# A change to a kernel

A Trainium2 kernel in raw Bass. Each change is traced through the code before it is run; then its result is given, and at the end why.

## The inputs

The reference program's inputs, by name, type and shape:

~~~text
x: float32 [16, 64, 64, 128]
L0_conv_wf0: float32 [128, 128]
L0_conv_uf0: float32 [128, 128]
L0_conv_bf0: float32 [128]
L0_conv_wf1: float32 [128, 128]
L0_conv_uf1: float32 [128, 128]
L0_conv_bf1: float32 [128]
L0_conv_wi: float32 [128, 128]
L0_conv_ui: float32 [128, 128]
L0_conv_bi: float32 [128]
L0_conv_wo: float32 [128, 128]
L0_conv_uo: float32 [128, 128]
L0_conv_bo: float32 [128]
L0_conv_wc: float32 [128, 128]
L0_conv_uc: float32 [128, 128]
L0_conv_bc: float32 [128]
L1_attn_gamma: float32 [128]
L1_attn_beta: float32 [128]
L1_attn_w_qkv: float32 [128, 384]
L1_attn_w_out: float32 [128, 128]
L1_attn_b_out: float32 [128]
L1_attn_conv_w: float32 [8, 1, 33, 1]
L1_ffn_W: float32 [128, 128]
L1_ffn_V: float32 [128, 128]
L1_ffn_gamma: float32 [128]
L1_ffn_beta: float32 [128]
~~~

## The kernel

This version passes the check below. Parts that the changes do not touch are left out, as marked.

~~~python
from contextlib import ExitStack
import concourse.bass as bass
from concourse import mybir
F32 = mybir.dt.float32
BF16 = mybir.dt.bfloat16
ALU = mybir.AluOpType
ACT = mybir.ActivationFunctionType
AX = mybir.AxisListType
P = 128
B = 16
G = 64
C = 128
# ... lines 13 to 42 left out
def group_norm_phase(nc, x, skew):
    with ExitStack() as ctx:
# ... lines 45 to 54 left out
        spread = m.sb("gn_spread", [P, 1])
# ... lines 56 to 117 left out
        def _(pe):
# ... lines 119 to 122 left out
            def spread_of_groups(k):
                pe.wait_ge(s_vec, VS * k + 4)
                nc.tensor.matmul(group[:, 0:1], avg[:, :], spread[:, :], start=True, stop=True).then_inc(s_group, 1)
# ... lines 126 to 156 left out
        def _(dve):
# ... lines 158 to 161 left out
            def centre(k):
# ... lines 163 to 167 left out
                nc.vector.scalar_tensor_tensor(out=spread[:, :], in0=dev[:, :], scalar=dev[:, 0:1], in1=mv[:, 1:2],
# ... lines 169 to 197 left out
def rows_of(pair):
    first = max(0, (pair * 2 * WIN - PERIOD * (SETS - 1) - G + 1) // (2 * WIN) * (2 * WIN))
    last = min(G, (pair + 1) * 2 * WIN)
# ... lines 201 to 210 left out
HEADS, DH, LM = 8, 16, 64
SEG = TOK // LM
PAIRS_H = HEADS // 2
# ... lines 214 to 237 left out
QUAD = 32
PIECE = 16 * SLOT
class Lead:
# ... lines 241 to 265 left out
    def fill_constants(self, pool, R):
# ... lines 267 to 277 left out
        for g in range(PAIRS_H):
            pool.wait_ge(s["sel"], g + 1)
            pool.memset(self.sel[QUAD * g:QUAD * g + 1, :], 1.0).then_inc(s["sel"], 1)
# ... lines 281 to 288 left out
def lstm_phase(nc, sems, spent, R, A, skew, hidden, weights, biases, x, wqkv, gamma, beta):
# ... lines 290 to 292 left out
    with ExitStack() as ctx:
# ... lines 294 to 307 left out
        lanes = [slice(LPC * c, LPC * c + LPC) for c in range(CHAINS)]
# ... lines 309 to 326 left out
        def sizes(like, u):
# ... lines 328 to 331 left out
            return slice(r0, r1), slice(r0 + 1, r1 + 1)
        def streamed(t):
            r0, r1 = joint_rows(t)
            r0, r1 = (r0, max(r1, LEAST)) if t < SPLIT0 else (min(r0, G - LEAST), r1)
            return slice(r0, r1), slice(r0 + 1, r1 + 1)
        def folded(rows):
            return slice(rows.start % HALF, rows.start % HALF + rows.stop - rows.start)
# ... lines 339 to 435 left out
        def _(pe):
# ... lines 437 to 472 left out
            def joint(p):
                for u in range(2 * WIN):
# ... lines 475 to 478 left out
                    bank = wide[t % 2]
# ... lines 480 to 488 left out
                    for g in range(5):
                        mm = nc.tensor.matmul(bank[g][:, :, at], w[W[g]][:, :], xw[q][:, :, k, rows],
# ... lines 491 to 500 left out
                    nc.tensor.matmul(bank[0][:, :, at], w[U[0]][:, :], up, start=False, stop=True, skip_group_check=True)
                    nc.tensor.matmul(bank[1][:, :, at], w[U[1]][:, :], left, start=False, stop=True,
# ... lines 503 to 505 left out
                    for g in (2, 3, 4):
                        mm = nc.tensor.matmul(bank[g][:, :, at], w[U[g]][:, :], hsum[:, :, rows],
# ... lines 508 to 643 left out
def landmark_phase(nc, sems, R, A, s_st, x, hidden, xnt, tokens, vals):
    with ExitStack() as ctx:
# ... lines 646 to 657 left out
        k_lp = [m.sb(f"a_k_lp{k}", [C, GT * P], BF16) for k in range(3)]
# ... lines 659 to 666 left out
        qbd_lp = m.sb("a_qbd_lp", [C, HEADS * LM], BF16)
# ... lines 668 to 677 left out
        S = [m.ps(f"a_s{g}", [P, 512]) for g in range(PAIRS_H)]
        turn = m.ps("a_turn", [P, GT, P])
        proj = m.ps("a_proj", [P, 512])
        L = m.ps("a_l", [P, 512])
# ... lines 682 to 689 left out
        NL = PAIRS_H * NG
        SLOTS = {2: (0, 6), 3: (6, 12), 4: (12, 18), 5: (18, 23), 6: (23, 28), 7: (28, 32)}
# ... lines 692 to 694 left out
        def spread(c):
            first, end = SLOTS[c]
            four = first + (1 if end - first == PAIRS_H + 2 else 0) + PAIRS_H
            return first, four, end
# ... lines 699 to 712 left out
        def before(p, c, k=1):
# ... lines 714 to 765 left out
        def _(pool):
            pool.memset(v[0][:, :], 1.0).then_inc(s["const"], 1)
            def norm(i, c):
                n = nth(i, c) - 1
                mean = mv[c % 2][:, :, 0]
                var = mv[c % 2][:, :, 1].unsqueeze(1).broadcast_to([P, 2, GT])
                wait(pool, "bn", n + 1)
                pool.tensor_tensor(vare[:, :, :], var, coef[:, :, :], ALU.mult).then_inc(s["pow"], 1)
                pool.wait_ge(s["pow"], 6 * n + 1)
                pool.tensor_tensor(vare[:, :, :], vare[:, :, :], plus[:, :, :], ALU.add).then_inc(s["pow"], 1)
                wait(pool, "xt", n)
                pool.tensor_tensor(xn[:, :, :], t[c % 2][:, :, :], mv[c % 2][:, :, 0:1].broadcast_to([P, GT, C]), ALU.subtract
                                   ).then_inc(s["pow"], 1)
                pool.wait_ge(s["pow"], 6 * n + 3)
                pool.tensor_tensor(r[:, :, :], vare[:, :, :], half[:, :, :], ALU.pow).then_inc(s["pow"], 1)
                pool.wait_ge(s["pow"], 6 * n + 4)
                pool.tensor_tensor(xn[:, :, :], xn[:, :, :], r[:, 1, :].unsqueeze(2).broadcast_to([P, GT, C]), ALU.mult
                                   ).then_inc(s["xn"], 1)
                tiles = slice(GT * c, GT * c + GT)
                pool.tensor_tensor(R.gain[:, bass.ds(i, 1), tiles], r[:, 0:1, :], one[:, :].unsqueeze(2).broadcast_to([P, 1, GT]),
                                   ALU.add).then_inc(s["pow"], 1)
                pool.tensor_tensor(R.loss[:, bass.ds(i, 1), tiles], r[:, 0:1, :], mean.unsqueeze(1), ALU.mult
                                   ).then_inc(s["pow"], 1)
            def round_keys(i, j, q):
                wait(pool, "kc", nth(i, j))
                wait(pool, "lp", NL * i + PAIRS_H * (j - 2) if j >= 3 else NL * i)
                pool.tensor_tensor(k_lp[j % 3][:, :], kT[q][:, 512 * j:512 * j + 512], one[:, :].broadcast_to([C, 512]), ALU.mult
                                   ).then_inc(s["rk"], 1)
            def clear_second_values():
                for c in range(CHAINS):
                    for q in range(2):
                        pool.wait_ge(s_st[c][q], 16 * PAIRS)
                pool.memset(v[1][:, :], 1.0).then_inc(s["const"], 1)
            def slot(p, c, q):
                if valid(p):
                    norm(p, c)
                if p == 0 and c == GT:
                    clear_second_values()
                if valid(p - 1):
                    for j in ROUNDED.get(c, ()):
                        round_keys(p - 1, j, 1 - q)
            each_period(pool, slot)
        @block.tensor
        def _(pe):
            pe.wait_ge(s["const"], CONST)
            pe.wait_ge(s["sel"], SEL)
            pe.wait_ge(s["w"], 48)
            def turn_hidden(i, c):
                wait(pe, "hc", nth(i, c))
                if nth(i, c) == 2:
                    wait(pe, "add", 1)
                wait(pe, "xnT", nth(i, c) - 2)
                for k in range(GT):
                    mt = nc.tensor.transpose(turn[:, k, :], hrow[c % 2][:, P * k:P * k + P], R.ident[:, :])
                mt.then_inc(s["ht"], 1)
            def turn_normed(i, c):
                wait(pe, "xn", nth(i, c))
                wait(pe, "add", min(nth(i, c) + 1, NG * B))
                for k in range(GT):
                    mt = nc.tensor.transpose(turn[:, k, :], xn[:, k, :], R.ident[:, :])
                mt.then_inc(s["xt"], 1)
            def keys(i, c):
                wait(pe, "xnT", nth(i, c))
                wait(pe, "valc", nth(i, c) - 1)
                nc.tensor.matmul(proj[:, :], w[:, C:2 * C], xnT[c % 4][:, :], start=True, stop=True).then_inc(s["km"], 1)
            def values(i, c):
                wait(pe, "kc", nth(i, c))
                for k in range(GT):
                    mt = nc.tensor.matmul(proj[:, P * k:P * k + P], xnT[c % 4][:, P * k:P * k + P], w[:, 2 * C:3 * C],
                                          start=True, stop=True)
                mt.then_inc(s["vm"], 1)
            def landmarks(i):
                wait(pe, "xm", nth(i, NG - 1))
                wait(pe, "ctx", CTX * (i - 1))
                nc.tensor.matmul(L[:, 0:LM], w[:, 0:C], xm[:, :], start=True, stop=True)
                nc.tensor.matmul(L[:, LM:2 * LM], w[:, C:2 * C], xm[:, :], start=True, stop=True).then_inc(s["lm"], 1)
            def landmark_scores(i, q):
                wait(pe, "set", SET * i + 4)
                for g in range(PAIRS_H):
                    mt = nc.tensor.matmul(L[:, P + LM * g:P + LM * g + LM], qbd[q][:, P * g:P * g + P], kl[:, :], start=True, stop=True)
                mt.then_inc(s["lm"], 1)
            def rounded_scores(i, j, bank, free):
                if j % PAIRS_H == 0:
                    wait(pe, "rk", NG * i + j // PAIRS_H + 1)
                if j == 0:
                    wait(pe, "set", SET * i + 7)
                wait(pe, "mx", free)
                g = j % PAIRS_H
                nc.tensor.matmul(bank[:, :], qbd_lp[:, P * g:P * g + P], k_lp[j // PAIRS_H % 3][:, :], start=True, stop=True
                                 ).then_inc(s["lp"], 1)
            def turn_maxima(i):
                wait(pe, "set", SET * i + 11)
                nc.tensor.transpose(L[:, 0:P], m3[:, :], R.ident[:, :]).then_inc(s["lm"], 1)
            def scores(i, c, q):
                wait(pe, "exp", PAIRS_H * (nth(i, c) - 1))
                if c == 0:
                    wait(pe, "set", SET * (i + 1))
                if i + 1 < B and c - 1 in SLOTS:
                    wait(pe, "mx", NL * (i + 1) + spread(c - 1)[1])
                for g in range(PAIRS_H):
                    rows = slice(QUAD * g, QUAD * g + QUAD)
                    nc.tensor.matmul(S[g][:, :], sel[rows, :], m3row[q][rows, :].unsqueeze(1).broadcast_to([QUAD, GT, P]),
                                     start=True, stop=False)
                for k in range(GT):
                    at = 512 * c + P * k
                    for g in range(PAIRS_H):
                        rows = slice(QUAD * g, QUAD * g + QUAD)
                        ms = nc.tensor.matmul(S[g][:, P * k:P * k + P], kT[q][rows, at:at + P], qbd[q][rows, P * g:P * g + P],
                                              start=False, stop=k == GT - 1)
                ms.then_inc(s["s"], 1)
            def weigh(i, c, q):
                wait(pe, "exp", PAIRS_H * nth(i, c))
                if c == 0:
                    wait(pe, "ctx", CTX * (i - 1) + 1)
                for k in range(GT):
                    for h in range(2):
                        for g in range(PAIRS_H):
                            at = VROW * (GT * c + k) + (DH + 1) * (2 * g + h)
                            mw = nc.tensor.matmul(pv[QUAD * g:QUAD * g + QUAD, LM * h:LM * h + LM], v[q][:, at:at + QUAD],
                                                  p3[c % 2][g][:, P * k + LM * h:P * k + LM * h + LM],
                                                  start=c == 0 and k == 0 and h == 0, stop=c == NG - 1 and k == GT - 1,
                                                  skip_group_check=True)
                mw.then_inc(s["pvd"], 1)
            def context(i):
                wait(pe, "ctx", CTX * i + 1)
                nc.tensor.transpose(L[:, 0:P], pvs[:, :], R.ident[:, :]).then_inc(s["turnc"], 1)
            def slot(p, c, q):
                i, d = before(p, c)
                i2, d2 = before(p, c, 2)
                j, e = before(p - 2, c)
                maxima = valid(p - 1) and c in SLOTS
                if maxima:
                    first, four, end = spread(c)
                if valid(p - 2) and c:
                    scores(p - 2, c, q)
                if valid(p):
                    turn_hidden(p, c)
                if c == 0 and valid(p - 2):
                    turn_maxima(p - 2)
                if c == 1 and valid(p - 1):
                    landmarks(p - 1)
                if maxima and first < four - PAIRS_H:
                    rounded_scores(p - 1, first, L, NL * (p - 1) + first)
                if valid(i2):
                    values(i2, d2)
                if valid(j) and c == 0:
                    weigh(j, e, j % 2)
                if valid(i):
                    turn_normed(i, d)
                if c == 0 and valid(p - 2):
                    scores(p - 2, 0, q)
                if maxima:
                    if valid(p - 2):
                        wait(pe, "exp", PAIRS_H * nth(p - 2, c))
                    for g in range(PAIRS_H):
                        rounded_scores(p - 1, four - PAIRS_H + g, S[g], NL * (p - 1) + (spread(c - 1)[1] if c - 1 in SLOTS else 0))
                if valid(j) and c:
                    weigh(j, e, j % 2)
                if valid(i):
                    keys(i, d)
                if c == 0 and valid(p - 3):
                    context(p - 3)
                if maxima and four < end:
                    rounded_scores(p - 1, four, L, NL * (p - 1) + four - PAIRS_H)
                if c == 1 and valid(p - 1):
                    landmark_scores(p - 1, 1 - q)
            each_period(pe, slot)
            weigh(B - 1, NG - 1, 1)
            context(B - 1)
        @block.scalar
        def _(act):
            act.wait_ge(s["w"], 48)
            def unskew(i, c):
                if c == 0:
                    act.wait_ge(s_hid, 16 * HEAD * (i + 1))
                elif c > 1:
                    act.wait_ge(s_hid_rest[(c + 8) // 2], 16 * (i + 1))
                wait(act, "ht", nth(i, c) - 2)
                rows = GT * P // G
                start = (SLOT + 1) * rows * c + 1
                nc.scalar.activation(hrow[c % 2][:, :].rearrange("c (i j) -> c i j", j=G),
                                     strided(hid[:, start:start + 1], [[SLOT + 1, rows], [SLOT, G]]),
                                     ACT.Identity).then_inc(s["hc"], 1)
            def copy_normed(i, c):
                wait(act, "xt", nth(i, c))
                stored(act, s_stx, nth(i, c) - 4)
                wait(act, "xm", nth(i, c) - 4)
                wait(act, "vm", nth(i, c) - 4)
                nc.scalar.activation(xnT[c % 4][:, :], turn[:, :, :].rearrange("c k t -> c (k t)"), ACT.Identity,
                                     bias=bet[:, 0:1], scale=gam[:, 0:1]).then_inc(s["xnT"], 1)
            def copy_keys(i, c, q):
                wait(act, "km", nth(i, c))
                if i == 1 and c == 0:
                    act.wait_ge(s["const"], CONST + 2)
                wait(act, "s", nth(i - 2, c))
                wait(act, "rk", nth(i - 2, c))
                nc.scalar.activation(kT[q][:, 512 * c:512 * c + 512], proj[:, :], ACT.Identity).then_inc(s["kc"], 1)
            def copy_values(i, c, q):
                wait(act, "vm", nth(i, c))
                if i < 2 and c == 0:
                    act.wait_ge(s["const"], CONST + 1 + i)
                wait(act, "pvd", nth(i - 2, c))
                stored(act, s_stv, nth(i - 2, c))
                nc.scalar.activation(v[q][:, GT * VROW * c:GT * VROW * (c + 1)].rearrange("p (a d) -> p a d", d=DH + 1)[:, :, 0:DH],
                                     proj[:, :].rearrange("p (a d) -> p a d", d=DH), ACT.Identity).then_inc(s["valc"], 1)
            def exponentials(i, c):
                wait(act, "s", nth(i, c))
                wait(act, "pvd", nth(i, c) - 2)
                for g in range(PAIRS_H):
                    nc.scalar.activation(p3[c % 2][g][:, :], S[g][:, :], ACT.Exp).then_inc(s["exp"], 1)
            def slot(p, c, q):
                i, d = before(p, c)
                i2, d2 = before(p, c, 2)
                if valid(p - 2) and c:
                    exponentials(p - 2, c)
                if valid(i2):
                    copy_values(i2, d2, i2 % 2)
                if c == 2 and valid(p - 1):
                    wait(act, "set", SET * (p - 1) + 7)
                    nc.scalar.activation(e2x[:, :, :], e2[:, :, :], ACT.Exp).then_inc(s["e2"], 1)
                if valid(i):
                    copy_normed(i, d)
                if c + 1 < NG:
                    if valid(p):
                        unskew(p, c + 1)
                elif valid(p + 1):
                    unskew(p + 1, 0)
                if valid(p - 2) and c == 0:
                    exponentials(p - 2, 0)
                if valid(i):
                    copy_keys(i, d, i % 2)
            unskew(0, 0)
            each_period(act, slot)
        @block.vector
        def _(dve):
            dve.wait_ge(s["const"], CONST)
            def add_hidden(i, c):
                dve.wait_ge(s_xin[c % 4], 16 * (2 * i + c // 4 + 1))
                stored(dve, s_stt, nth(i, c) - 2)
                wait(dve, "pow", 6 * (nth(i, c) - 2))
# ... lines 1006 to 1016 left out
            def landmark_sums(i, c):
# ... lines 1018 to 1020 left out
                at = slice(512 // SEG * c, 512 // SEG * (c + 1))
                nc.vector.tensor_reduce(xm[:, at], xnT[c % 4][:, :].rearrange("c (l k) -> c l k", k=SEG), AX.X, ALU.add).then_inc(s["xm"], 1)
            def rounded_max(i, j, bank):
                c, g = j // PAIRS_H, j % PAIRS_H
                wait(dve, "lp", NL * i + j + 1)
                nc.vector.tensor_reduce(m3p[:, g, c:c + 1], bank[:, :], AX.X, ALU.max).then_inc(s["mx"], 1)
            def after(i, k):
                wait(dve, "set", SET * i + k)
            def landmarks(i, q):
                wait(dve, "lm", 3 * i + 1)
                nc.vector.tensor_scalar(ql[:, :], L[:, 0:LM], DH ** -0.5 / SEG, None, ALU.mult).then_inc(s["set"], 1)
                nc.vector.tensor_scalar(kl[:, :], L[:, LM:2 * LM], 1.0 / SEG, None, ALU.mult).then_inc(s["set"], 1)
# ... lines 1033 to 1038 left out
                nc.vector.tensor_copy(qbd_lp[:, :], qbd[q][:, :]).then_inc(s["set"], 1)
            def landmark_maxima(i):
                scores = L[:, P:P + PAIRS_H * LM].rearrange("p (g l) -> p g l", l=LM)
# ... lines 1042 to 1054 left out
            def merge_maxima(i):
                wait(dve, "mx", NL * (i + 1))
                nc.vector.tensor_reduce(m3[:, :].rearrange("p (g a) -> p g a", a=QUAD)[:, :, 0], m3p[:, :, :], AX.X, ALU.max
                                        ).then_inc(s["set"], 1)
            def score_shift(i, q):
                wait(dve, "lm", 3 * i + 3)
                nc.vector.tensor_scalar(m3row[q][:, :], L[:, 0:P], -1.0, None, ALU.mult).then_inc(s["set"], 1)
# ... lines 1062 to 1064 left out
            def context(i):
                wait(dve, "turnc", i + 1)
                split = L[:, 0:P].rearrange("p (g d) -> p g d", d=QUAD)
# ... lines 1068 to 1071 left out
            def slot(p, c, q):
                i, d = before(p, c)
                maxima = valid(p - 1) and c in SLOTS
                if maxima:
                    first, four, end = spread(c)
# ... lines 1077 to 1082 left out
                if maxima and first < four - PAIRS_H:
                    rounded_max(p - 1, first, L)
# ... lines 1085 to 1089 left out
                if maxima:
                    for g in range(PAIRS_H):
                        rounded_max(p - 1, four - PAIRS_H + g, S[g])
                if valid(i):
                    landmark_sums(i, d)
                if maxima and four < end:
                    rounded_max(p - 1, four, L)
# ... lines 1097 to 1108 left out
PCH = 8
# ... lines 1110 to 1117 left out
class Early:
    def __init__(self, m, sems):
# ... lines 1120 to 1136 left out
        self.s = {n: sems.sem("o_" + n) for n in ("w", "const", "mask", "pair", "keep", "setup")}
# ... lines 1138 to 1151 left out
def pinv_phase(nc, sems, R, E, band, xnt, tokens, vals, taps, wqkv, w_out, b_out, ffn_wT):
    with ExitStack() as ctx:
# ... lines 1154 to 1167 left out
        bank = [m.ps(f"i_bank{k}", [P, PCH, LM]) for k in range(4)]
# ... lines 1169 to 1200 left out
        chunk = [slice(PCH * c, PCH * c + PCH) for c in range(NCH)]
        quads = [slice(QCH * c, QCH * c + QCH) for c in range(NQC)]
        HEAD = [slice(0, LM), slice(LM, 2 * LM)]
# ... lines 1204 to 1242 left out
        def _(pool):
# ... lines 1244 to 1261 left out
            for g in range(PAIRS_H):
                tile = E.ind[QUAD * g:QUAD * g + QUAD, :, :]
# ... lines 1264 to 1284 left out
        def _(pe):
            pe.wait_ge(s_const, 4)
            for c in range(NCH):
                if c >= 4:
                    pe.wait_ge(s_col, c - 3)
                nc.tensor.matmul(flat(bank[c % 4][:, :, :]), halves[:, :], flat(x[:, chunk[c], :]), start=True, stop=True).then_inc(s_x, 1)
            pe.wait_ge(s_norm, 4)
            for c in range(NQC):
# ... lines 1293 to 1296 left out
                for j in range(QCH):
                    for r, side in TILES:
                        mt = nc.tensor.matmul(bank[2 * (c % 2) + r][HEAD[side], j, :], x[HEAD[r], 2 * (QCH * c + j) + side, :],
                                              eye[1.0][HEAD[r], :], start=True, stop=True)
                mt.then_inc(s_x, 1)
            for c in range(NQC):
                pe.wait_ge(s_xc, 2 * (c + 2) + 2)
                for j in range(QCH):
                    n = QCH * c + j
                    for r, side in TILES:
                        mt = nc.tensor.matmul(bank[2 * (c % 2) + r][HEAD[side], j, :], xT[HEAD[r], side, n, :], xT[HEAD[r], side, n, :],
                                              start=True, stop=True)
                mt.then_inc(s_x, 1)
            def product(k, c, left, sem):
                for j in range(QCH):
                    n = QCH * c + j
                    for r, side in TILES:
                        mt = nc.tensor.matmul(bank[2 * (c % 2) + r][HEAD[side], j, :], left(r, side, n), tm[HEAD[r], side, n, :],
# ... lines 1315 to 1362 left out
            for n in range(NP):
                for h in HEAD:
                    out = bank[n // 32][h, n % 32 // 4, DH * (n % 4):DH * (n % 4) + DH]
# ... lines 1366 to 1368 left out
        def _(act):
            for c in range(NQC):
                act.wait_ge(s_x, NCH + c + 1)
                for r in range(2):
                    nc.scalar.activation(xT[:, r, quads[c], :], bank[2 * (c % 2) + r][:, :, :], ACT.Identity).then_inc(s_xc, 1)
            act.wait_ge(s_norm, 9)
            for c in range(NQC):
                act.wait_ge(s_x, NCH + NQC + c + 1)
                for r in range(2):
                    nc.scalar.activation(pz[:, 0, r, quads[c], :], bank[2 * (c % 2) + r][:, :, :], ACT.Identity, scale=inv[:, 0:1]
                                         ).then_inc(s_xc, 1)
            for k in range(PINV_ITERS):
                low = 1 if k == PINV_ITERS - 1 else 0
                for e in range(2 * NQC):
                    act.wait_ge(s_pz, 2 * NQC * k + e + 1)
                    at = slice(QCH // 2 * e, QCH // 2 * (e + 1))
# ... lines 1385 to 1389 left out
        def _(dve):
# ... lines 1391 to 1401 left out
            for c in range(NCH):
                dve.wait_ge(s_x, c + 1)
                nc.vector.tensor_reduce(cmax[:, c:c + 1], flat(bank[c % 4][:, :, :]), AX.X, ALU.max).then_inc(s_col, 1)
# ... lines 1405 to 1409 left out
            def second_product(k, c):
                dve.wait_ge(s_q, 2 * NQC * k + DONE[0, c])
                for r in range(2):
                    nc.vector.tensor_tensor(tm[:, r, quads[c], :], both(15.0), bank[2 * (c % 2) + r][:, :, :], ALU.subtract
                                            ).then_inc(s_t2, 1)
            def last_product(k, c):
                dve.wait_ge(s_q, 2 * NQC * k + DONE[1, c])
                for r in range(2):
                    nc.vector.scalar_tensor_tensor(out=tq[:, r, quads[c], :], in0=bank[2 * (c % 2) + r][:, :, :], scalar=-0.25,
# ... lines 1419 to 1433 left out
            nc.vector.tensor_reduce(E.pair_mask[:, :, :], R.head_mask[:, :, :].rearrange("c (g a) l -> c a l g", a=2), AX.X, ALU.add
                                    ).then_inc(E.s["pair"], 1)
            for h in range(2):
                taken = R.ident[:, DH * (1 - h):P:QUAD]
# ... lines 1438 to 1441 left out
            for q in range(2):
                nc.vector.tensor_copy(c3[:, 32 * q:32 * q + 32, :].rearrange("p n d -> p (n d)"),
                                      flat(bank[q][:, :, :])).then_inc(s_z, 1)
def output_phase(nc, sems, R, E, xnt, tokens, vals, recips, t2, wx, wx_stats):
    with ExitStack() as ctx:
# ... lines 1447 to 1509 left out
        def _(sp):
# ... lines 1511 to 1525 left out
            def pack(b, c):
                wait(sp, "denc", 2 * nth(b, c))
                wait(sp, "rec", nth(b, c) - 1)
                for h, tile in enumerate((even[c % 2], odd[c % 2])):
                    row = DH * (1 - h)
                    sp.dma_start(den_packed[LM * h:LM * h + LM, :], tile[row:C:QUAD, :].rearrange("g (j e) -> g j e", j=DH)
                                 ).then_inc(s_packed, 16)
            def spread(b, c):
                wait(sp, "rec", nth(b, c))
                if nth(b, c) > 1:
                    sp.wait_ge(s_rden, 16 * (nth(b, c) - 1))
                for h in range(2):
                    sp.dma_start(recips.rearrange("(g a) (j e) -> a g j e", a=2, j=DH)[h], rec_packed[LM * h:LM * h + LM, :]
                                 ).then_inc(s_spread, 16)
# ... lines 1540 to 1543 left out
            def slot(b, c, q, first, last):
# ... lines 1545 to 1550 left out
                if precedes(c, 1, first):
                    spread(b, c - 1)
# ... lines 1553 to 1571 left out
            spread(B - 1, NG - 1)
# ... lines 1573 to 1585 left out
        def _(pool):
            pool.wait_ge(s["const"], CONST)
            pool.wait_ge(s["mask"], PAIRS_H)
            pool.wait_ge(s["pair"], 1)
# ... lines 1590 to 1600 left out
            def set_contexts(b, q, h):
                rows = slice(LM * h, LM * h + LM)
# ... lines 1603 to 1662 left out
        def _(pe):
# ... lines 1664 to 1683 left out
            def scores(b, c, q):
# ... lines 1685 to 1688 left out
                for g in range(PAIRS_H):
                    rows = slice(QUAD * g, QUAD * g + QUAD)
                    nc.tensor.matmul(bank_s[g][:, :], ind[rows, :, :].rearrange("c a l -> c (a l)"), negm[c % 2][rows, :],
                                     start=True, stop=False)
                for g in range(PAIRS_H):
                    rows = slice(QUAD * g, QUAD * g + QUAD)
# ... lines 1695 to 1697 left out
            def weigh(b, c, q):
                wait(pe, "exp", PAIRS_H * nth(b, c))
                for h in range(2):
                    rows = slice(LM * h, LM * h + LM)
                    for g in range(PAIRS_H):
                        mp = nc.tensor.matmul(bank_pv[h][QUAD * g:QUAD * g + QUAD, :], zb[q][rows, g, :], p1[g][rows, :],
                                              start=True, stop=True)
                mp.then_inc(s["pv"], 1)
            def convolve(b, c, out):
                half, pair = c // GT, c % GT
                pe.wait_ge(s_v[half], 128 * (b + 1))
                turns = out.rearrange("p (n e) -> p n e", e=2 * DH)
                for a in range(2):
                    h = 2 * pair + a
# ... lines 1712 to 1789 left out
        def _(act):
# ... lines 1791 to 1798 left out
            def copy_convolved(b, c, q, bank):
                half, pair = c // GT, c % GT
                wait(act, "conv", NG * b + c + 1)
                nc.scalar.activation(res[q][:, NT // 2 * half:NT // 2 * half + NT // 2, 2 * DH * pair:2 * DH * pair + 2 * DH],
                                     bank.rearrange("p (n e) -> p n e", e=2 * DH), ACT.Copy).then_inc(s["convc"], 1)
# ... lines 1804 to 1865 left out
        def _(dve):
            dve.wait_ge(s["const"], CONST)
            dve.wait_ge(s["keep"], 4)
            def maxima(b, c, k):
                wait(dve, "lp", GT * (nth(b, c) - 1) + k + 1)
                wait(dve, "mt", nth(b, c) - 1)
                nc.vector.tensor_reduce(m1[:, k, :].rearrange("p (g r) -> p g r", r=QUAD)[:, :, 0:2],
# ... lines 1873 to 1880 left out
                    dve.wait_ge(s_t2[c % 2], 8 * (nth(b, c) - 1 - c % 2))
                nc.vector.tensor_tensor(out[:, :, :], bank_x[:, :, :], bs[c % 4][:, :, :], ALU.add).then_inc(s["res"], 1)
                wait(dve, "res", nth(b, c))
                for k in range(GT):
                    nc.vector.bn_stats(st[:, k, :], out[:, k, :])
                dve.drain()
                for k in range(GT):
                    ms = nc.vector.bn_aggr(mv[:, k, :], st[:, k:k + 1, :])
                ms.then_inc(s["bn"], 1)
            def statistics(b, c):
                wait(dve, "wxc", nth(b, c))
                nc.vector.bn_stats(fst[:, c % NG, :], wxs[c % 2][:, :]).then_inc(s["fst"], 1)
                if c % NG == NG - 1:
                    wait(dve, "fst", nth(b, c))
                    at = b - 1 if c < 0 else b
                    nc.vector.tensor_scalar(wx_stats[:, bass.ds(at, 1), :], fst[:, :, :].rearrange("c k s -> c (k s)").unsqueeze(1),
                                            1.0, None, ALU.mult).then_inc(s["stats"], 1)
            def add_convolved(b, c):
                wait(dve, "att", nth(b, c))
                wait(dve, "ct", nth(b, c))
                wait(dve, "wo", nth(b, c) - 1)
                nc.vector.tensor_tensor(oT[:, :], att[c % 2][:, :], bank_y[:, :], ALU.add).then_inc(s["add"], 1)
            def reciprocals(b, c):
                dve.wait_ge(s_packed, 32 * nth(b, c))
                if nth(b, c) > 1:
                    dve.wait_ge(s_spread, 32 * (nth(b, c) - 1))
                nc.vector.reciprocal(rec_packed[:, :], den_packed[:, :]).then_inc(s["rec"], 1)
            def merge(b, c):
                wait(dve, "pvc", nth(b, c))
                wait(dve, "add", nth(b, c) - 2)
                nc.vector.scalar_tensor_tensor(out=att[c % 2][:, :], in0=odd[c % 2][:, :], scalar=keep[1][:, 0:1], in1=pvs[c % 2][:, :],
                                               op0=ALU.mult, op1=ALU.add).then_inc(s["merge"], 1)
            def normalise(b, c):
                wait(dve, "merge", nth(b, c))
                dve.wait_ge(s_rden, 16 * nth(b, c))
                nc.vector.tensor_tensor(att[c % 2][:, :], att[c % 2][:, :], rden[c % 2][:, :], ALU.mult).then_inc(s["att"], 1)
            def slot(b, c, q, first, last):
                if follows(c, 1, last):
                    for k in range(GT):
                        maxima(b, c + 1, k)
                if precedes(c, 3, first):
                    residual(b, c - 3)
                if precedes(c, 1, first):
                    reciprocals(b, c - 1)
                    merge(b, c - 1)
                if precedes(c, 2, first):
                    normalise(b, c - 2)
                if precedes(c, 5, first):
                    if c == 5 and b:
                        wait(dve, "stats", b)
                    statistics(b, c - 5)
                if precedes(c, 2, first):
                    add_convolved(b, c - 2)
            for k in range(GT):
                maxima(0, 0, k)
            each_image(dve, slot)
            residual(B - 1, NG - 3)
            reciprocals(B - 1, NG - 1)
            merge(B - 1, NG - 1)
            normalise(B - 1, NG - 2)
            add_convolved(B - 1, NG - 2)
            statistics(B - 1, NG - 5)
            residual(B - 1, NG - 2)
            normalise(B - 1, NG - 1)
            add_convolved(B - 1, NG - 1)
            statistics(B - 1, NG - 4)
            statistics(B - 1, NG - 3)
            residual(B - 1, NG - 1)
            statistics(B - 1, NG - 2)
            statistics(B - 1, NG - 1)
RT = P
RC = 32
CHUNKS = RT // RC
BLOCKS = TOK // RT
PIECES = 4
PT = RC // PIECES
FILL = 384
ROUNDS = 2
def recurrence_phase(nc, sems, t2, wx, wx_stats, ffn_v_t, gamma, beta, out):
    with ExitStack() as ctx:
        m = Memory(nc, ctx)
        vT = m.sb("f_vT", [C, C])
        gam = m.sb("f_gamma", [C, 1])
        bet = m.sb("f_beta", [C, 1])
        ident = m.sb("f_ident", [P, P])
        mv = m.sb("f_mv", [C, 2])
        vare = m.sb("f_vare", [C, 1])
        half = m.sb("f_half", [C, 1])
        rstd = m.sb("f_rstd", [C, 1])
        scale = m.sb("f_scale", [C, 1])
        moved = m.sb("f_moved", [C, 1])
        shift = m.sb("f_shift", [C, 1])
        wxb = [m.sb(f"f_wx{q}", [C, B, RT]) for q in range(2)]
        wxn = [m.sb(f"f_wxn{q}", [C, RT, B]) for q in range(2)]
        t2b = [m.sb(f"f_t2{q}", [P, B, C]) for q in range(2)]
        y = [m.sb(f"f_y{q}", [C, RT, B]) for q in range(2)]
        sums = [m.sb(f"f_sum{q}", [P, B, C]) for q in range(2)]
        idle = m.sb("f_idle", [C, FILL], BF16)
        acc = [m.ps(f"f_acc{k}", [C, RC, B]) for k in range(2)]
        turned = [m.ps(f"f_turned{k}", [P, 4, C]) for k in range(2)]
        junk = m.ps("f_junk", [C, FILL])
        s_w = sems.sem("f_weights")
        s_const = sems.sem("f_const")
        s_bn = sems.sem("f_bn")
        s_rstd = sems.sem("f_rstd")
        s_wx = [sems.sem(f"f_wx{q}") for q in range(2)]
        s_t2 = [sems.sem(f"f_t2{q}") for q in range(2)]
        s_norm = sems.sem("f_norm")
        s_pre = sems.sem("f_pre")
        s_mm = sems.sem("f_mm")
        s_y = sems.sem("f_y")
        s_turn = sems.sem("f_turn")
        s_sum = sems.sem("f_sum")
        s_out = [sems.sem(f"f_out{q}") for q in range(2)]
        GR = B // 4
        TURN0, SUM0 = 2 * GR, 2
        block = ctx.enter_context(nc.Block())
        def each_pair(eng, body):
            for q in range(2):
                body(q, q, q == 0, False)
            inner = BLOCKS - 4
            with eng.Fori(0, ROUNDS) as i:
                for k in range(inner // ROUNDS):
                    body(inner // ROUNDS * i + 2 + k, k % 2, False, False)
            for q in range(2):
                body(BLOCKS - 2 + q, q, False, q == 1)
        @block.sync
        def _(sp):
            for dst, src in ((vT[:, :], ffn_v_t), (gam[:, :], gamma.rearrange("(p a) -> p a", a=1)),
                             (bet[:, :], beta.rearrange("(p a) -> p a", a=1))):
                sp.dma_start(dst, src).then_inc(s_w, 16)
            for q in range(2):
                sp.sem_inc(s_out[q], 16 * GR)
            def load_wx(T, q):
                for g in range(GR):
                    sp.dma_start(wxb[q][:, 4 * g:4 * g + 4, :], wx[4 * g:4 * g + 4, :, bass.ds(T * RT, RT)].rearrange("b c t -> c b t")
                                 ).then_inc(s_wx[q], 16)
            def load_t2(T, q):
                for g in range(GR):
                    sp.dma_start(t2b[q][:, 4 * g:4 * g + 4, :], t2[4 * g:4 * g + 4, bass.ds(T * RT, RT), :].rearrange("b p c -> p b c")
                                 ).then_inc(s_t2[q], 16)
            def store(T, q):
                for g in range(GR):
                    sp.wait_ge(s_sum, SUM0 + GR * T + g + 1)
                    sp.dma_start(out[4 * g:4 * g + 4, bass.ds(T * RT, RT), :].rearrange("b p c -> p b c"), sums[q][:, 4 * g:4 * g + 4, :]
                                 ).then_inc(s_out[q], 16)
            def body(T, q, first, last):
                if not first:
                    store(T - 1, 1 - q)
                if not last:
                    load_t2(T + 1, 1 - q)
                if not isinstance(T, int) or T + 2 < BLOCKS:
                    sp.wait_ge(s_norm, T + 1)
# ... lines 2034 to 2050 left out
        def _(dve):
# ... lines 2052 to 2061 left out
            dve.wait_ge(s_bn, 4)
            nc.vector.tensor_tensor(shift[:, :], bet[:, :], moved[:, :], ALU.subtract).then_inc(s_bn, 1)
            dve.wait_ge(s_bn, 5)
            def normalise(T, q):
                dve.wait_ge(s_wx[q], 16 * GR * (T // 2 + 1) if isinstance(T, int) else 8 * GR * (T - q) + 16 * GR)
                if not isinstance(T, int) or T >= 2:
                    dve.wait_ge(s_pre, CHUNKS * (T - 1))
                nc.vector.tensor_scalar(wxn[q][:, :, :], wxb[q][:, :, :].rearrange("c b t -> c t b"), scale[:, 0:1], shift[:, 0:1],
                                        ALU.mult, ALU.add).then_inc(s_norm, 1)
            def add(T, q):
                pair = 8 * GR * (T - q) + 16 * GR
                dve.wait_ge(s_t2[q], pair)
                dve.wait_ge(s_out[q], pair)
                for g in range(GR):
                    dve.wait_ge(s_turn, TURN0 + GR * T + g + 1)
                    at = slice(4 * g, 4 * g + 4)
                    nc.vector.tensor_tensor(sums[q][:, at, :], turned[g % 2][:, :, :], t2b[q][:, at, :], ALU.add).then_inc(s_sum, 1)
            def body(T, q, first, last):
                if not last:
                    normalise(T + 1, 1 - q)
                if not first:
                    add(T - 1, 1 - q)
            normalise(0, 0)
            each_pair(dve, body)
            add(BLOCKS - 1, 1)
        @block.tensor
        def _(pe):
            pe.sem_inc(s_turn, TURN0)
            pe.wait_ge(s_w, 48)
            pe.wait_ge(s_const, 4)
            def lay(T, q, k, piece):
                if piece == 0 and k == 0:
                    pe.wait_ge(s_norm, T + 1)
                at = slice(RC * k + PT * piece, RC * k + PT * piece + PT)
                for g in range(P // QUAD):
                    rows = slice(QUAD * g, QUAD * g + QUAD)
                    mm = nc.tensor.matmul(acc[k % 2][rows, PT * piece:PT * piece + PT, :], ident[:, rows], wxn[q][:, at, :],
                                          start=piece == 0, stop=False, skip_group_check=True)
                if piece == PIECES - 1:
                    mm.then_inc(s_pre, 1)
            def turn(T, q, b):
                g = b // 4
                if b % 4 == 0:
                    pe.wait_ge(s_sum, GR * T + g + 1)
                for h in range(P // QUAD):
                    rows = slice(QUAD * h, QUAD * h + QUAD)
                    mt = nc.tensor.matmul(turned[g % 2][rows, b % 4, :], y[q][:, rows, b], ident[:, :], start=True, stop=True)
                if b % 4 == 3:
                    mt.then_inc(s_turn, 1)
            def keep_warm():
                for g in range(P // QUAD):
                    rows = slice(QUAD * g, QUAD * g + QUAD)
                    nc.tensor.matmul(junk[rows, :], idle[:, 0:QUAD], idle[:, :], start=True, stop=True)
            def body(T, q, first, last):
                for u in range(RT):
                    k, t = u // RC, u % RC
                    pe.wait_ge(s_y, RT * T + u + 1)
                    before = y[q][:, u - 1, :] if u else y[1 - q][:, RT - 1, :]
                    for g in range(P // QUAD):
                        rows = slice(QUAD * g, QUAD * g + QUAD)
                        mm = nc.tensor.matmul(acc[k % 2][rows, t, :], vT[:, rows], before, start=False, stop=True,
                                              skip_group_check=True)
                    mm.then_inc(s_mm, 1)
                    spare = True
                    if t % 2 == 0 and t // 2 < PIECES and not (last and k == CHUNKS - 1):
                        spare = False
                        if k < CHUNKS - 1:
                            lay(T, q, k + 1, t // 2)
                        else:
                            lay(T + 1, 1 - q, 0, t // 2)
                    b = 4 * k + (t - 2 * PIECES) // 4
                    if not first and 2 * PIECES <= t < 2 * PIECES + 16 and t % 4 == 0:
                        spare = False
                        turn(T - 1, 1 - q, b)
                    if spare:
                        keep_warm()
                        keep_warm()
            for piece in range(PIECES):
                lay(0, 0, 0, piece)
            each_pair(pe, body)
            pe.wait_ge(s_y, TOK + 1)
            for b in range(B):
                turn(BLOCKS - 1, 1, b)
        @block.scalar
        def _(act):
            def body(T, q, first, last):
                act.wait_ge(s_turn, GR * T + GR)
                for u in range(RT):
                    act.wait_ge(s_mm, RT * T + u + 1)
                    nc.scalar.activation(y[q][:, u, :], acc[u // RC % 2][:, u % RC, :], ACT.Sigmoid).then_inc(s_y, 1)
            each_pair(act, body)
WEIGHTS = ["wf0", "uf0", "bf0", "wf1", "uf1", "bf1", "wi", "ui", "bi", "wo", "uo", "bo", "wc", "uc", "bc"]
def program(nc, args, out):
    def scratch(name, shape):
        return nc.dram_tensor(name, shape, F32, kind="Internal").ap()
    skew = scratch("skew", (LANES, C, STEPS * G))
    hidden = scratch("hidden", (LANES, C, STEPS * SLOT))
    xnt = scratch("xnt", (B, C, TOK))
    tokens = scratch("tokens", (B, TOK, C))
    vals = scratch("vals", (B, TOK + 2 * EDGE, VROW))
    band = scratch("band", (HEADS, P, BAND))
    recips = scratch("recips", (HEADS, 512))
    t2 = scratch("t2", (B, TOK, C))
    wx = scratch("wx", (B, C, TOK))
    lstm = {n: args["L0_conv_" + n] for n in WEIGHTS}
    attn = {n: args["L1_attn_" + n] for n in ("gamma", "beta", "w_qkv", "w_out", "b_out", "conv_w")}
    with ExitStack() as ctx:
        sems = Memory(nc, ctx)
        spent = group_norm_phase(nc, args["x"], skew)
        wx_stats = sems.sb("wx_stats", [C, B, NG * 6])
        with ExitStack() as attention:
            R = Resident(Memory(nc, attention))
            with ExitStack() as landmark:
                A = Lead(Memory(nc, landmark), sems)
                s_st = lstm_phase(nc, sems, spent, R, A, skew, hidden, lstm, lstm, args["x"], attn["w_qkv"], attn["gamma"], attn["beta"])
                for sem in spent:
                    nc.release_semaphore(sem)
                landmark_phase(nc, sems, R, A, s_st, args["x"], hidden, xnt, tokens, vals)
            E = Early(Memory(nc, attention), sems)
            pinv_phase(nc, sems, R, E, band, xnt, tokens, vals, attn["conv_w"], attn["w_qkv"], attn["w_out"], attn["b_out"], args["L1_ffn_W"])
            output_phase(nc, sems, R, E, xnt, tokens, vals, recips, t2, wx, wx_stats)
        recurrence_phase(nc, sems, t2, wx, wx_stats, args["L1_ffn_V"], args["L1_ffn_gamma"], args["L1_ffn_beta"], out)
def kernel(**inputs):
    import numpy as np
    import concourse.bacc as bacc
    from concourse.bass_utils import run_bass_kernel_spmd
    nc = bacc.Bacc("TRN2", target_bir_lowering=False, num_devices=1)
    arrays, args = {}, {}
    for name, value in inputs.items():
        a = np.asarray(value)
        if name == "x":
            a = a.reshape(B, TOK, C)
        elif name == "L1_attn_conv_w":
            a = a[:, 0, ::-1, 0]
        elif name in ("L1_ffn_W", "L1_ffn_V"):
            a = a.T
        arrays[f"in_{name}"] = np.ascontiguousarray(a)
        args[name] = nc.dram_tensor(f"in_{name}", a.shape, mybir.dt.from_np(a.dtype), kind="ExternalInput").ap()
    out = nc.dram_tensor("out", (B, TOK, C), F32, kind="ExternalOutput").ap()
    program(nc, args, out)
    r = run_bass_kernel_spmd(nc, [arrays], core_ids=[0])
    return np.asarray(r.results[0]["out"]).reshape(B, G, G, C)
~~~

## The check

Each version is built for the chip and then run in the instruction-level simulator with its race detector on. The run must end, and the outputs must be finite and agree with the reference within bounds. A version can fail by a data race, a semaphore race, a deadlock, NaN or inf, wrong values, a read of memory that it has not written, or a refusal by the build. The simulator fills memory that was never written with NaN and refuses most reads of bytes that still belong to an earlier tile. The race detector takes semaphore waits and drains, with what follows from them, as order. Queue order serves between TensorE's matmuls and transposes, except in the row-tile case below; on another engine it does not order a compute instruction's write after an earlier compute instruction's read, whatever the distance. It also counts as data races, when nothing orders them, two engines on one PSUM bank and 32-partition quadrant, reads included; two matmuls from different row tiles of one tiling mode into one bank and quadrant; and two Pool instructions in which different Q7 cores both read or both write the same 16 partitions, the cores being counted from each operand's start partition. A wait on an engine's compute instruction covers its earlier compute instructions. Most reads of SBUF or PSUM bytes last written under another tensor's name are refused, padding included.

## Change 1, to the kernel above

~~~diff
--- before.py
+++ after.py
@@ -844,14 +844,14 @@
                 for g in range(PAIRS_H):
                     mt = nc.tensor.matmul(L[:, P + LM * g:P + LM * g + LM], qbd[q][:, P * g:P * g + P], kl[:, :], start=True, stop=True)
                 mt.then_inc(s["lm"], 1)
-            def rounded_scores(i, j, bank, free):
+            def rounded_scores(i, j, bank, free, rows):
                 if j % PAIRS_H == 0:
                     wait(pe, "rk", NG * i + j // PAIRS_H + 1)
                 if j == 0:
                     wait(pe, "set", SET * i + 7)
                 wait(pe, "mx", free)
                 g = j % PAIRS_H
-                nc.tensor.matmul(bank[:, :], qbd_lp[:, P * g:P * g + P], k_lp[j // PAIRS_H % 3][:, :], start=True, stop=True
+                nc.tensor.matmul(bank[:, :], qbd_lp[rows, P * g:P * g + P], k_lp[j // PAIRS_H % 3][rows, :], start=True, stop=True
                                  ).then_inc(s["lp"], 1)
             def turn_maxima(i):
                 wait(pe, "set", SET * i + 11)
@@ -905,7 +905,7 @@
                 if c == 1 and valid(p - 1):
                     landmarks(p - 1)
                 if maxima and first < four - PAIRS_H:
-                    rounded_scores(p - 1, first, L, NL * (p - 1) + first)
+                    rounded_scores(p - 1, first, L, NL * (p - 1) + first, slice(0, C))
                 if valid(i2):
                     values(i2, d2)
                 if valid(j) and c == 0:
@@ -918,7 +918,10 @@
                     if valid(p - 2):
                         wait(pe, "exp", PAIRS_H * nth(p - 2, c))
                     for g in range(PAIRS_H):
-                        rounded_scores(p - 1, four - PAIRS_H + g, S[g], NL * (p - 1) + (spread(c - 1)[1] if c - 1 in SLOTS else 0))
+                        j = four - PAIRS_H + g
+                        pair = QUAD * (j % PAIRS_H)
+                        rounded_scores(p - 1, j, S[g], NL * (p - 1) + (spread(c - 1)[1] if c - 1 in SLOTS else 0),
+                                       slice(pair, pair + QUAD))
                 if valid(j) and c:
                     weigh(j, e, j % 2)
                 if valid(i):
@@ -926,7 +929,7 @@
                 if c == 0 and valid(p - 3):
                     context(p - 3)
                 if maxima and four < end:
-                    rounded_scores(p - 1, four, L, NL * (p - 1) + four - PAIRS_H)
+                    rounded_scores(p - 1, four, L, NL * (p - 1) + four - PAIRS_H, slice(0, C))
                 if c == 1 and valid(p - 1):
                     landmark_scores(p - 1, 1 - q)
             each_period(pe, slot)
~~~

### Trace

1. The diff, hunk by hunk.
 - Hunk 1: `rounded_scores` gains `rows`; its matmul reads `qbd_lp[rows, P * g:P * g + P]` and `k_lp[...][rows, :]` and still writes `bank[:, :]` and increments `s["lp"]`.
 - Hunk 2: the first call into bank `L` passes `slice(0, C)`.
 - Hunk 3: the four calls into `S[0..3]` now compute `j = four - PAIRS_H + g` and `pair = QUAD * (j % PAIRS_H)` in `slot`, and pass `slice(pair, pair + QUAD)`.
 - Hunk 4: the last call into `L` passes `slice(0, C)`.

2. Hunk 1, operands. Both operands start at the same partition (0, 32, 64 or 96), K = 32, M = 128, N = 512, with fp32 output filling one 2 KiB bank. The Trainium skill's TensorE page allows a tile at (32i, 0) where both operands start there. `scores` already slices `sel[rows, :]` and `kT[q][rows, ...]` the same way. The operands are legal.

3. Values: does dropping 96 contraction rows change the product? `landmark_scores` contracts `qbd[q][:, P * g:P * g + P]` over all 128 rows to get the scores of pair g, while `scores` contracts only rows 32g to 32g+31 of the same columns. The two agree only if the other rows are zero. `qbd_lp` is a `tensor_copy` of `qbd[q]`. The column block is chosen by `g = j % PAIRS_H` and the row tile by `QUAD * (j % PAIRS_H)`, so they match. The product is unchanged.

4. Row tiles on one bank. `SLOTS[2] = (0, 6)` gives four = 0+1+4 = 5, so j = 1..4 and row tiles 1, 2, 3, 0 go into S[0], S[1], S[2], S[3]. `SLOTS[3]` gives four = 11 and j = 7..10, row tiles 3, 0, 1, 2. `SLOTS[7] = (28, 32)` gives four = 32 and j = 28..31, row tiles 0..3. `scores` writes S[g] from row tile g. Different row tiles therefore meet in one bank, where the PSUM page says software must order them.
 Does something order `scores(p - 2, c)` before the rounded matmuls? `wait(pe, "exp", PAIRS_H * nth(p - 2, c))` does: ScalarE's exponentials waited on `s` from those scores. For rounded matmuls before the next scores, `wait(pe, "mx", NL * (i + 1) + spread(c - 1)[1])` covers the maxima, each of which waited on `lp`. Between rounded groups without scores, the `free` argument gives the same `mx` count: 5 before slot 3, 11 before slot 4, 27 before slot 7. Into `scores(p - 2, 0)`, `wait(pe, "set", SET * (i + 1))` follows `merge_maxima`, which waited on `mx` at NL*(i+1). All of these are closed by semaphores.

5. Within one group, four row tiles go to four different banks, so they may overlap harmlessly. Each increments `lp`. The TensorE page states that matmuls complete in program order, so the reader's count NL*i+j+1 names the right one.

6. Hunks 2 and 4: `slice(0, C)` is 0..127, the same access as before. Closed.

7. Hunk 3, names. What else in `slot` is called `j`? At the top stands `i, d = before(p, c)`, `i2, d2 = before(p, c, 2)` and `j, e = before(p - 2, c)`. The later line `if valid(j) and c:` followed by `weigh(j, e, j % 2)` reads `j` after the new loop. The loop is in the same function, so `j = four - PAIRS_H + g` overwrites the image index. After the loop j = four - 1: 4 in slot 2, 10 in slot 3, 16 in slot 4, 21 in slot 5, 26 in slot 6, 31 in slot 7. The old code had the expression only as an argument. The name `pair` is not used elsewhere in `slot`.

8. First trip: p = 0. `valid(p - 1)` is false, so `maxima` is false and `j` stays invalid. No effect.
 p = 1, c = 2: `maxima` is true with p-1 = 0. Originally `j, e = before(-1, 2)`, which is one step back, image -1 and chunk 1, so `weigh` was skipped. Now j = 4 and e = 1. The definition of `valid` is in left-out lines; its uses (`valid(p - 2)`, `valid(p - 3)`, `valid(p + 1)`) require it to accept image indices inside 0..15, and 4 is inside.
 So TensorE issues `weigh(4, 1, 0)`.

9. What does that call wait for? `wait(pe, "exp", PAIRS_H * nth(i, c))` with i = 4, c = 1. From `wait(act, "hc"/"exp")` usage and `NG * b + c + 1` elsewhere, nth(4, 1) = 8*4+1+1 = 34, so the threshold is 136. `exp` is incremented only in `exponentials`, four per chunk, called under `valid(p - 2)`. At p = 1 none has run and the value is 0. Each exponential first waits on `s`, which only TensorE's `scores` raises, and `scores(0, 0)` is issued at p = 2, behind this wait in TensorE's own queue. TensorE cannot reach it.

10. Consequences for the other engines: DVE takes its S maxima, then waits in later slots for `lp`; ScalarE stalls on `km`, since `keys(i, d)` follows the blocked `weigh`; Pool stalls after them. Nothing raises `exp`. If the first wait were somehow met, slot 3 would ask for image 10, and slot 4 would have j = 16, skipping real weighings, so the values would be wrong too. The hang precedes that.

11. Weighing. The row tile change itself is ordered and keeps the products. The rebinding of `j` puts TensorE at `exp` >= 136 in period 1, slot 2, with `exp` at 0 and its only producers behind that wait, on every schedule. Wrong values from mis-indexed weighings come only after it. The forecast is a deadlock.

Verdict before the run: it deadlocks (chance of passing: 3 in 100).

### Result

The version deadlocked.

~~~text
DeadlockException: Deadlock detected!
simulate(): machine quiescent with 50 timeline(s) still parked — deadlock:
  core 0 I-13804: parked on SemWait { wait: SyncWait { sync_type: semaphore, id: 146, ant_name: Some("a_add"), wait_mode: sem_ge_imm, wait_value: Some(12), wait_reg: None }, receive_overhead_ns: 0 }
  core 0 I-15462: parked on SemWait { wait: SyncWait { sync_type: semaphore, id: 147, ant_name: Some("a_bn"), wait_mode: sem_ge_imm, wait_value: Some(12), wait_reg: None }, receive_overhead_ns: 35 }
  core 0 I-17455: parked on SemWait { wait: SyncWait { sync_type: semaphore, id: 164, ant_name: Some("a_exp"), wait_mode: sem_ge_imm, wait_value: Some(136), wait_reg: None }, receive_overhead_ns: 29 }
[cut]
~~~

## Trying a fix

Steps 7 to 9 found this fault. The third parked line of the message is their wait: `a_exp` at 136 is PAIRS_H * nth(4, 1), asked for by the stray `weigh(4, 1, 0)`. The repair must leave the `j` of `before(p - 2, c)` intact, so the new local takes another name.

~~~diff
--- before.py
+++ after.py
@@ -919,7 +919,7 @@
                         wait(pe, "exp", PAIRS_H * nth(p - 2, c))
                     for g in range(PAIRS_H):
-                        j = four - PAIRS_H + g
-                        pair = QUAD * (j % PAIRS_H)
-                        rounded_scores(p - 1, j, S[g], NL * (p - 1) + (spread(c - 1)[1] if c - 1 in SLOTS else 0),
+                        n = four - PAIRS_H + g
+                        pair = QUAD * (n % PAIRS_H)
+                        rounded_scores(p - 1, n, S[g], NL * (p - 1) + (spread(c - 1)[1] if c - 1 in SLOTS else 0),
                                        slice(pair, pair + QUAD))
                 if valid(j) and c:
~~~

With `n` in the loop, `weigh(j, e, j % 2)` again gets the image from `before(p - 2, c)`, and no other printed line of `slot` uses `n`. What the deadlock hid is the row tiling: different row tiles reach one S bank in successive slots, but the `exp`, `mx` and `set` waits separate them. The dropped rows of `qbd_lp` are likely zero, as `scores` relies on the same blocks. A missed ordering of row tiles is the remaining risk, and a small one. Chance of passing: 86 in 100.

The patched version passed the check.

The run confirms that renaming the local to `n` cures the fault: `weigh` gets its image index back and the row-tiled matmuls stay, so no part of the change is given up. It also found the outputs within bounds and no race between row tiles on the S banks. It does not show what the left-out fill of `qbd` holds; the patched version was not run on a chip.

## Why change 1 failed

The deciding rule comes from the code: one Python name serves two purposes, and a semaphore wait built from the overwritten value cannot be met: only ScalarE's exponentials raise `exp`, and the `scores` they wait for stand behind that wait in TensorE's own queue. A chip would hang too, since the Trainium skill's page on debugging hangs lists unsatisfiable waits as a cause. The passing kernel was protected by never rebinding `j` in `slot`.

The trace in hindsight. The trace's forecast was right, by the real cause. Steps 7 to 9 decided it.

Step 9 quotes `wait(act, "hc"/"exp")`, which is not printed; `NG * b + c + 1` is, and gives nth(4, 1) = 34.

Step 10 is false in "then waits in later slots for `lp`": four = 5 < end = 6, so `rounded_max(p - 1, four, L)` waits in slot 2 itself for `lp` 6, while TensorE has issued five.

Step 3's "The product is unchanged" rests on the left-out fill of `qbd`, and `valid`, `before` and `nth` are also left out; the parked wait for `a_exp` at 136 fits the reading of them in steps 8 and 9. The patched version did run the row-tiled matmuls, and its pass bears out steps 4 and 5 within the check's bounds. The second fault that step 10 foresaw, mis-indexed weighings, went with the rebinding of `j`.

To carry over. When a change names an expression inside a long Python function that emits instructions, look for that name among the function's earlier assignments and later reads. Then work out the first wait built from the overwritten value.
